# Rescheduling of the last layer-1 tiles, mask handling, LayerNorm statistics and low-rank routing across the engines

A Trainium2 kernel in raw Bass for eight cores, reviewed for correctness before it was run.

## The reference

~~~python
import numpy as np
import jax
import jax.numpy as jnp
def _softmax(x, axis=-1):
    return jax.nn.softmax(x, axis=axis)
def _gelu(x):
    return jax.nn.gelu(x, approximate=True)
def _silu(x):
    return jax.nn.silu(x)
def _sigmoid(x):
    return jax.nn.sigmoid(x)
def _layernorm(x, axis=-1, eps=1e-5):
    m = jnp.mean(x, axis=axis, keepdims=True)
    v = jnp.var(x, axis=axis, keepdims=True)
    return (x - m) / jnp.sqrt(v + eps)
def _scatter_add(tgt, idx, src, axis=0):
    return tgt.at[idx].add(src)
def _segment_sum(src, seg, n):
    return jax.ops.segment_sum(src, seg, n)
kernel_name = 'mk_seq_postln_d1_jaxref_4096_a33fb0'
def setup_inputs(seed: int = 0):
    np.random.seed(seed)
    _w = jnp.asarray
    def _L0_attn_setup():
        import jax, jax.numpy as jnp
        import numpy as np
        BH = 32
        BW = 32
        key = jax.random.key(seed)
        k1, k2, k3, k4 = jax.random.split(key, 4)
        B, S, K, N = (2, 2048, 4096, 4096)
        data = jax.random.normal(k1, (B, S, K), dtype=jnp.float32)
        weight = jax.random.normal(k2, (N, K), dtype=jnp.float32) * 0.02
        bias = jax.random.normal(k3, (N,), dtype=jnp.float32) * 0.02
        Nb, Kb = (N // BH, K // BW)
        block_on = jax.random.uniform(k4, (Nb, Kb)) < 0.3
        mask = jnp.repeat(jnp.repeat(block_on, BH, axis=0), BW, axis=1).astype(jnp.int32)
        return {'data': data, 'mask': mask, 'weight': weight, 'bias': bias}
    _L0_attn_in = _L0_attn_setup()
    def _L0_ffn_setup():
        import jax, jax.numpy as jnp
        import numpy as np
        E = 8
        R = 16
        TOP_K = 2
        SCALING = 32.0 / 16.0
        D_IN = 4096
        D_OUT = 4096
        key = jax.random.key(seed)
        ks = jax.random.split(key, 6)
        x = jax.random.normal(ks[0], (4, 2048, D_IN), jnp.float32)
        Wb = jax.random.normal(ks[1], (D_OUT, D_IN), jnp.float32) * 0.02
        bias = jax.random.normal(ks[2], (D_OUT,), jnp.float32) * 0.02
        Wr = jax.random.normal(ks[3], (E, D_IN), jnp.float32) * 0.01
        A = jax.random.normal(ks[4], (E, R, D_IN), jnp.float32) * (1.0 / np.sqrt(D_IN))
        Bm = jax.random.normal(ks[5], (E, D_OUT, R), jnp.float32) * 0.01
        return {'x': x, 'Wb': Wb, 'bias': bias, 'Wr': Wr, 'A': A, 'Bm': Bm}
    _L0_ffn_in = _L0_ffn_setup()
    _d = {
        "L0_attn_data": _L0_attn_in["data"],
        "L0_attn_mask": _L0_attn_in["mask"],
        "L0_attn_weight": _L0_attn_in["weight"],
        "L0_attn_bias": _L0_attn_in["bias"],
        "L0_ffn_Wb": _L0_ffn_in["Wb"],
        "L0_ffn_bias": _L0_ffn_in["bias"],
        "L0_ffn_Wr": _L0_ffn_in["Wr"],
        "L0_ffn_A": _L0_ffn_in["A"],
        "L0_ffn_Bm": _L0_ffn_in["Bm"],
    }
    _x0 = _d["L0_attn_data"]
    _d["L0_attn_data"] = jax.random.normal(jax.random.fold_in(jax.random.key(seed), 1), (4, 4096, 4096), dtype=_x0.dtype)
    del _x0
    return _d
def reference(L0_attn_data, L0_attn_mask, L0_attn_weight, L0_attn_bias, L0_ffn_Wb, L0_ffn_bias, L0_ffn_Wr, L0_ffn_A, L0_ffn_Bm):
    def _L0_attn_ref(data, mask, weight, bias):
        import jax, jax.numpy as jnp
        import numpy as np
        BH = 32
        BW = 32
        N, K = weight.shape
        Nb, Kb = (N // BH, K // BW)
        bm = mask.reshape(Nb, BH, Kb, BW).sum(axis=(1, 3)) > 0
        wb = weight.reshape(Nb, BH, Kb, BW) * bm[:, None, :, None].astype(weight.dtype)
        w = wb.reshape(N, K)
        out = jnp.einsum('bsk,nk->bsn', data, w) + bias
        return out
    def _L0_ffn_ref(x, Wb, bias, Wr, A, Bm):
        import jax, jax.numpy as jnp
        import numpy as np
        E = 8
        R = 16
        TOP_K = 2
        SCALING = 32.0 / 16.0
        D_IN = 4096
        D_OUT = 4096
        xf = x.reshape(-1, x.shape[-1])
        T = xf.shape[0]
        logits = xf @ Wr.T
        probs = jax.nn.softmax(logits, axis=-1)
        topk_p, topk_i = jax.lax.top_k(probs, TOP_K)
        topk_p = topk_p / jnp.sum(topk_p, axis=-1, keepdims=True)
        w = jnp.zeros((T, E), xf.dtype).at[jnp.arange(T)[:, None], topk_i].add(topk_p)
        h = jnp.einsum('ti,eri->ter', xf, A)
        lora = jnp.einsum('ter,te,eor->to', h, w, Bm) * SCALING
        base = xf @ Wb.T + bias
        out = (base + lora).reshape(*x.shape[:-1], D_OUT)
        return out
    x = L0_attn_data
    x = _layernorm(x + _L0_attn_ref(x, L0_attn_mask, L0_attn_weight, L0_attn_bias), axis=-1)
    x = _layernorm(x + _L0_ffn_ref(x, L0_ffn_Wb, L0_ffn_bias, L0_ffn_Wr, L0_ffn_A, L0_ffn_Bm), axis=-1)
    return x
~~~

## The kernel before

This version passed the check below.

~~~python
import contextlib
import numpy as np
import ml_dtypes
import concourse.bass as bass
import concourse.mybir as mybir
from concourse.bass_utils import run_bass_kernel_spmd
F32 = mybir.dt.float32
BF16 = mybir.dt.bfloat16
I32 = mybir.dt.int32
AX = mybir.AxisListType.X
ALU = mybir.AluOpType
AF = mybir.ActivationFunctionType
BF = ml_dtypes.bfloat16
D = 4096
KT = D // 128
T = 2048
TW = 512
NTC = T // TW
E = 8
R = 16
ER = E * R
EPS = 1e-5
NCORES = 8
NW = 4
WT = KT + 1
NB = 4
NST = 4
NXR = 4
NSQ = 2
NO = 4
GRP = 4
def make_units():
    u = [(0, n, tc) for tc in range(4) for n in range(GRP)]
    u += [(0, n, tc) for n in range(GRP, KT - GRP) for tc in range(4)]
    u += [(0, n, tc) for tc in range(4) for n in range(KT - GRP, KT)]
    u += [(1, n, tc) for tc in (0, 1) for n in range(GRP)]
    u += [(1, n, tc) for n in range(GRP, KT) for tc in (0, 1)]
    u += [(2, n, tc) for n in range(KT - GRP) for tc in (2, 3)]
    u += [(2, n, tc) for tc in (2, 3) for n in range(KT - GRP, KT)]
    return u
UNITS = make_units()
NO_OF = {u: i + 1 for i, u in enumerate(UNITS)}
L1_UNITS = 128
L2A_END = 192
NUNITS = len(UNITS)
def tile_no(ph, n):
    return ph * KT + n
LAST_OF_TILE = {}
for _i, (_ph, _n, _tc) in enumerate(UNITS):
    LAST_OF_TILE[tile_no(_ph, _n)] = _i + 1
def build_program():
    nc = bass.Bass("TRN2", target_bir_lowering=False,
                   dynamic_dma_scratch_size=8192)
    def dram_in(name, shape, dt=F32):
        return nc.dram_tensor(name, shape, dt, kind="ExternalInput").ap()
    xk = dram_in("xk", [NTC, 8, 128, 4 * TW])
    xr = dram_in("xr", [KT, NTC, 128, TW])
    mask = dram_in("mask", [KT, 128, 4096], I32)
    w0 = dram_in("w0", [KT, 128, KT * 128])
    wb = dram_in("wb", [KT, 128, WT * 128])
    ba = dram_in("ba", [128, KT])
    bf_ = dram_in("bf", [128, KT])
    wr = dram_in("wr", [128, KT * E])
    am = dram_in("am", [128, KT * ER])
    out = nc.dram_tensor("out", [NTC, KT, 128, TW], F32,
                         kind="ExternalOutput").ap()
    rdr = nc.dram_tensor("rdr", [NTC, KT, 128, TW], BF16, kind="Internal").ap()
    udr = nc.dram_tensor("udr", [2, KT, 128, TW], BF16, kind="Internal").ap()
    identc = nc.inline_tensor(np.eye(128, dtype=BF), name="identc").ap()
    onesc = nc.inline_tensor(np.ones((128, 128), dtype=np.float32),
                             name="onesc").ap()
    selm = np.zeros((128, E), dtype=np.float32)
    for j in range(4):
        selm[32 * j:32 * j + E] = np.eye(E, dtype=np.float32)
    selc = nc.inline_tensor(selm, name="selc").ap()
    with contextlib.ExitStack() as st:
        sem = lambda name: st.enter_context(nc.semaphore(name))
        sbuf = lambda name, shape, dt: st.enter_context(
            nc.sbuf_tensor(name, shape, dt))
        psum = lambda name: st.enter_context(
            nc.psum_tensor(name, [128, 512], F32))
        X = sbuf("X", [128, NTC * KT * TW], BF16)
        wt = [sbuf(f"wt{i}", [128, WT * 128], BF16) for i in range(NW)]
        ovA = sbuf("ovA", [128, 4096], BF16)
        ovB = sbuf("ovB", [128, 4096], BF16)
        mstg = [ovA[:, i * 2048:(i + 1) * 2048] for i in range(2)]
        at = ovA[:, :]
        ostg = [ovA[:, i * 1024:(i + 1) * 1024].bitcast(F32) for i in range(NO)]
        xres = [ovB[:, i * 1024:(i + 1) * 1024].bitcast(F32)
                for i in range(NXR)]
        g_t = ovB[:, 0:2048]
        wx = ovB[:, 2048:2560]
        wnx = ovB[:, 2560:3072]
        stg = [sbuf(f"stg{i}", [128, TW], BF16) for i in range(NST)]
        S1 = sbuf("S1", [128, T], F32)
        S2 = sbuf("S2", [128, T], F32)
        sq = [sbuf(f"sq{i}", [128, TW], F32) for i in range(NSQ)]
        tmp = sbuf("tmp", [128, 2 * TW], F32)
        rstd = sbuf("rstd", [128, TW], F32)
        nmr = sbuf("nmr", [128, TW], F32)
        lgT = sbuf("lgT", [128, TW], F32)
        ident = sbuf("ident", [128, 128], BF16)
        onesf = sbuf("onesf", [128, 128], F32)
        sel = sbuf("sel", [128, E], F32)
        bat = sbuf("bat", [128, KT], F32)
        bft = sbuf("bft", [128, KT], F32)
        wrt = sbuf("wrt", [128, KT * E + 24], BF16)
        bs = sbuf("bs", [128, 4], F32)
        q = sbuf("q", [128, 4], F32)
        m1 = sbuf("m1", [128, 4], F32)
        dlt = sbuf("dlt", [128, 4 * E], F32)
        exr = sbuf("exr", [128, 4 * E], F32)
        lm = sbuf("lm", [128, 4 * E], F32)
        m2 = sbuf("m2", [128, 4], F32)
        msk = sbuf("msk", [128, 4 * E], F32)
        wv = sbuf("wv", [128, 4 * E], F32)
        smr = sbuf("smr", [128, 4], F32)
        rsr = sbuf("rsr", [128, 4], F32)
        wn = sbuf("wn", [128, 4 * E], BF16)
        pm = [psum(f"pm{i}") for i in range(NB)]
        ph_ = psum("ph")
        plog = psum("plog")
        pstA = psum("pstA")
        pstB = psum("pstB")
        def xt(tc, kt):
            o = (tc * KT + kt) * TW
            return X[:, o:o + TW]
        def xpiece(tc, p):
            o = (tc * KT + 4 * p) * TW
            return X[:, o:o + 4 * TW]
        s_x = [[sem(f"s_x{tc}_{p}") for p in range(8)] for tc in range(NTC)]
        s_r = [[sem(f"s_r{tc}_{p}") for p in range(8)] for tc in range(NTC)]
        s_w = [sem(f"s_w{i}") for i in range(NW)]
        s_mask = [sem(f"s_mask{i}") for i in range(2)]
        s_xres = [sem(f"s_xres{i}") for i in range(NXR)]
        s_spill = [sem(f"s_spill{i}") for i in range(NST)]
        s_urel = [sem(f"s_urel{i}") for i in range(NST)]
        s_out = [sem(f"s_out{i}") for i in range(NO)]
        s_at = sem("s_at")
        s_wr = sem("s_wr")
        s_const = [sem(f"s_const{i}") for i in range(5)]
        s_zero = sem("s_zero")
        s_mred = sem("s_mred")
        s_wm = sem("s_wm")
        s_unit = sem("s_unit")
        s_evict = sem("s_evict")
        s_s1 = sem("s_s1")
        s_sq = sem("s_sq")
        s_s2 = sem("s_s2")
        s_st = sem("s_st")
        s_var = sem("s_var")
        s_ln = sem("s_ln")
        s_rstd = sem("s_rstd")
        s_x1 = sem("s_x1")
        s_h = sem("s_h")
        s_lg = sem("s_lg")
        s_lgc = sem("s_lgc")
        s_tok = sem("s_tok")
        s_dlt = sem("s_dlt")
        s_exp = sem("s_exp")
        s_wn = sem("s_wn")
        s_wexp = sem("s_wexp")
        s_wx = sem("s_wx")
        s_g = sem("s_g")
        s_fin = sem("s_fin")
        s_v = sem("s_v")
        block = st.enter_context(nc.Block())
        @block.gpsimd
        def _(g):
            def load_mask(n):
                for h in range(2):
                    k = 2 * n + h
                    if k >= 2:
                        g.wait_ge(s_mred, k - 1)
                    g.dma_start(mstg[h], mask[n, :, h * 2048:(h + 1) * 2048]
                                ).then_inc(s_mask[h], 16)
            def load_w(ph, n):
                i = tile_no(ph, n)
                if i >= NW:
                    g.wait_ge(s_unit, LAST_OF_TILE[i - NW])
                if ph == 0:
                    g.dma_start(wt[i % NW][:, 0:KT * 128], w0[n, :, :]
                                ).then_inc(s_w[i % NW], 16)
                else:
                    g.dma_start(wt[i % NW][:, :], wb[n, :, :]
                                ).then_inc(s_w[i % NW], 16)
            def load_x(tc, p):
                g.dma_start(xpiece(tc, p), xk[tc, p, :, :]
                            ).then_inc(s_x[tc][p], 16)
            load_mask(0)
            load_w(0, 0)
            for p in range(8):
                load_x(0, p)
            load_mask(1)
            load_w(0, 1)
            for p in range(4):
                load_x(1, p)
            load_mask(2)
            load_w(0, 2)
            for p in range(4, 8):
                load_x(1, p)
            load_mask(3)
            load_w(0, 3)
            for tc in (2, 3):
                for p in range(8):
                    load_x(tc, p)
            for n in range(GRP, KT):
                load_mask(n)
                load_w(0, n)
            g.wait_ge(s_mred, 2 * KT)
            g.dma_start(at, am).then_inc(s_at, 16)
            g.wait_ge(s_zero, 1)
            g.dma_start(wrt[:, 0:KT * E], wr).then_inc(s_wr, 16)
            for ph in (1, 2):
                for n in range(KT):
                    load_w(ph, n)
        @block.sync
        def _(sy):
            sy.dma_start(bat[:, :], ba).then_inc(s_const[0], 16)
            sy.dma_start(bft[:, :], bf_).then_inc(s_const[1], 16)
            sy.dma_start(ident[:, :], identc).then_inc(s_const[2], 16)
            sy.dma_start(onesf[:, :], onesc).then_inc(s_const[3], 16)
            sy.dma_start(sel[:, :], selc).then_inc(s_const[4], 16)
            def reload(tc):
                sy.wait_ge(s_unit, NO_OF[(0, KT - 1, tc)])
                for p in range(8):
                    for kt in range(4 * p, 4 * p + 4):
                        i = NO_OF[(0, kt, tc)] - 1
                        sy.wait_ge(s_spill[i % NST], 16 * (i // NST + 1))
                    sy.dma_start(
                        xpiece(tc, p).rearrange("p (k t) -> p k t", t=TW),
                        rdr[tc, 4 * p:4 * p + 4, :, :].transpose([1, 0, 2])
                    ).then_inc(s_r[tc][p], 16)
            for i in range(L1_UNITS):
                _ph, n, tc = UNITS[i]
                if i >= NXR:
                    sy.wait_ge(s_evict, i - NXR + 1)
                sy.dma_start(xres[i % NXR], xr[n, tc, :, :]
                             ).then_inc(s_xres[i % NXR], 16)
                for c in range(3):
                    if i + 1 - NXR == NO_OF[(0, KT - 1, c)]:
                        reload(c)
            reload(3)
            for k in range(64 + 64):
                if k < 64:
                    i = NO_OF[(1, k % KT, k // KT)] - 1
                    sy.wait_ge(s_spill[i % NST], 16 * (i // NST + 1))
                    if k >= NST:
                        sy.wait_ge(s_fin, k - NST + 1)
                    else:
                        sy.wait_ge(s_spill[k % NST], 16 * (L2A_END // NST))
                        sy.wait_ge(s_s1, L2A_END)
                        sy.wait_ge(s_sq, L2A_END)
                    sy.dma_start(stg[k % NST][:, :], udr[k // KT, k % KT, :, :]
                                 ).then_inc(s_urel[k % NST], 16)
                if k >= NST:
                    j = k - NST
                    sy.wait_ge(s_fin, j + 1)
                    sy.dma_start(out[j // KT, j % KT, :, :], ostg[j % NO]
                                 ).then_inc(s_out[j % NO], 16)
            for j in range(124, 128):
                sy.wait_ge(s_fin, j + 1)
                sy.dma_start(out[j // KT, j % KT, :, :], ostg[j % NO]
                             ).then_inc(s_out[j % NO], 16)
            for s in s_out:
                sy.wait_ge(s, 16 * 128 // NO)
        @block.tensor
        def _(t):
            def stats(k, tc):
                t.wait_ge(s_s1, NO_OF[(0, KT - 1, tc)] if k < 4 else
                          NO_OF[(1 if tc < 2 else 2, KT - 1, tc)])
                t.wait_ge(s_s2, NO_OF[(0, KT - 1, tc)] if k < 4 else
                          NO_OF[(1 if tc < 2 else 2, KT - 1, tc)])
                if k == 0:
                    t.wait_ge(s_const[3], 16)
                else:
                    t.wait_ge(s_var, k)
                t.matmul(pstA[:, :], onesf[:, :], S1[:, tc * TW:(tc + 1) * TW],
                         start=True, stop=True)
                t.matmul(pstB[:, :], onesf[:, :], S2[:, tc * TW:(tc + 1) * TW],
                         start=True, stop=True).then_inc(s_st, 1)
            def low_rank(tc):
                if tc == 0:
                    t.wait_ge(s_at, 16)
                    t.wait_ge(s_wr, 16)
                else:
                    t.wait_ge(s_g, tc)
                for kt in range(KT):
                    if kt % 2 == 0:
                        t.wait_ge(s_x1, tc * 16 + kt // 2 + 1)
                    mm = t.matmul(ph_[:, :], at[:, kt * ER:(kt + 1) * ER],
                                  xt(tc, kt), start=(kt == 0),
                                  stop=(kt == KT - 1))
                mm.then_inc(s_h, 1)
                for kt in range(KT):
                    j = kt % 4
                    mm = t.matmul(plog[32 * j:32 * j + 32, :],
                                  wrt[:, kt * E:kt * E + 32], xt(tc, kt),
                                  start=(kt < 4), stop=(kt >= KT - 4))
                mm.then_inc(s_lg, 1)
            def by_token(tc):
                if tc == 0:
                    t.wait_ge(s_const[4], 16)
                t.wait_ge(s_lgc, tc + 1)
                for b in range(4):
                    mm = t.matmul(pstA[:, b * E:(b + 1) * E],
                                  lgT[:, b * 128:(b + 1) * 128], sel[:, :],
                                  start=True, stop=True)
                mm.then_inc(s_tok, 1)
            def expand(tc):
                if tc == 0:
                    t.wait_ge(s_const[2], 16)
                t.wait_ge(s_wn, tc + 1)
                for b in range(4):
                    mm = t.matmul(plog[:, b * 128:(b + 1) * 128],
                                  wnx[:, b * ER:(b + 1) * ER], ident[:, :],
                                  start=True, stop=True)
                mm.then_inc(s_wexp, 1)
            for i, (ph, n, tc) in enumerate(UNITS):
                slot = tile_no(ph, n) % NW
                w = wt[slot]
                first = ph > 0 and n == 0
                if ph == 1 and n == 0:
                    low_rank(tc)
                if (ph, n, tc) == (2, 0, 2):
                    low_rank(2)
                    t.wait_ge(s_lgc, 3)
                if (ph, n, tc) == (2, 0, 3):
                    low_rank(3)
                if ph == 0:
                    t.wait_ge(s_wm, n + 1)
                else:
                    t.wait_ge(s_w[slot], 16 * (tile_no(ph, n) // NW + 1))
                if i >= NB:
                    t.wait_ge(s_evict, i - NB + 1)
                bank = pm[i % NB]
                for kt in range(KT):
                    if ph == 0 and n == 0 and kt % 4 == 0:
                        t.wait_ge(s_x[tc][kt // 4], 16)
                    mm = t.matmul(bank[:, :], w[:, kt * 128:(kt + 1) * 128],
                                  xt(tc, kt), start=(kt == 0),
                                  stop=(ph == 0 and kt == KT - 1))
                    if first and kt == 5:
                        by_token(tc)
                    if first and kt == 28:
                        expand(tc)
                if ph > 0:
                    if first:
                        t.wait_ge(s_g, tc + 1)
                    mm = t.matmul(bank[:, :], w[:, KT * 128:(KT + 1) * 128],
                                  g_t[:, tc * TW:(tc + 1) * TW],
                                  start=False, stop=True)
                mm.then_inc(s_unit, 1)
                no = i + 1
                if no == 117:
                    stats(0, 0)
                if no == 122:
                    stats(1, 1)
                if no == 135:
                    stats(2, 2)
                if no == 144:
                    stats(3, 3)
                if no == 195:
                    stats(4, 0)
                if no == 212:
                    stats(5, 1)
                if no == 253:
                    stats(6, 2)
            stats(7, 3)
        @block.vector
        def _(v):
            vn = [0]
            def step(inst):
                inst.then_inc(s_v, 1)
                vn[0] += 1
                v.wait_ge(s_v, vn[0])
            def mask_tile(n):
                for h in range(2):
                    v.wait_ge(s_mask[h], 16 * (n + 1))
                    v.tensor_reduce(
                        bs[:, 2 * h:2 * h + 2].unsqueeze(2),
                        mstg[h].rearrange("p (b e) -> p b e", e=1024),
                        AX, ALU.add).then_inc(s_mred, 1)
                v.wait_ge(s_mred, 2 * n + 2)
                step(v.tensor_scalar(q[:, :], bs[:, :], 0.0, None, ALU.is_gt))
                slot = n % NW
                v.wait_ge(s_w[slot], 16 * (n // NW + 1))
                w = wt[slot][:, 0:KT * 128].rearrange("p (k m) -> p k m", m=128)
                for b in range(4):
                    wsl = w[:, :, b * 32:(b + 1) * 32]
                    mm = v.tensor_scalar(wsl, wsl, q[:, b:b + 1], None, ALU.mult)
                    if b < 3:
                        mm.then_inc(s_v, 1)
                        vn[0] += 1
                    else:
                        v.wait_ge(s_v, vn[0])
                        mm.then_inc(s_wm, 1)
            def evict(i):
                ph, n, tc = UNITS[i]
                bank = pm[i % NB]
                v.wait_ge(s_unit, i + 1)
                if ph == 2:
                    dst = xt(tc - 2, n)
                else:
                    dst = stg[i % NST][:, :]
                    if i >= NST:
                        v.wait_ge(s_s1, i - NST + 1)
                        v.wait_ge(s_sq, i - NST + 1)
                        v.wait_ge(s_spill[i % NST], 16 * (i // NST))
                if ph == 0:
                    v.wait_ge(s_xres[i % NXR], 16 * (i // NXR + 1))
                    v.scalar_tensor_tensor(
                        dst, bank[:, :], bat[:, n:n + 1], xres[i % NXR],
                        ALU.add, ALU.add).then_inc(s_evict, 1)
                else:
                    v.scalar_tensor_tensor(
                        dst, bank[:, :], bft[:, n:n + 1], xt(tc, n),
                        ALU.add, ALU.add).then_inc(s_evict, 1)
                sl = slice(tc * TW, (tc + 1) * TW)
                v.wait_ge(s_evict, i + 1)
                v.wait_ge(s_s1, i)
                if n == 0:
                    v.tensor_copy(S1[:, sl], dst).then_inc(s_s1, 1)
                else:
                    v.tensor_tensor(S1[:, sl], S1[:, sl], dst,
                                    ALU.add).then_inc(s_s1, 1)
                v.wait_ge(s_sq, i + 1)
                v.wait_ge(s_s2, i)
                if n == 0:
                    v.tensor_copy(S2[:, sl], sq[i % NSQ][:, :]
                                  ).then_inc(s_s2, 1)
                else:
                    v.tensor_tensor(S2[:, sl], S2[:, sl], sq[i % NSQ][:, :],
                                    ALU.add).then_inc(s_s2, 1)
            def moments(k):
                v.wait_ge(s_st, k + 1)
                if k > 4:
                    v.wait_ge(s_fin, (k - 4) * KT)
                step(v.tensor_scalar(nmr[:, :], pstA[:, :], 1.0 / D, None,
                                     ALU.mult))
                step(v.tensor_tensor(tmp[:, 0:TW], nmr[:, :], nmr[:, :],
                                     ALU.mult))
                step(v.scalar_tensor_tensor(rstd[:, :], pstB[:, :], 1.0 / D,
                                            tmp[:, 0:TW], ALU.mult,
                                            ALU.subtract))
                v.tensor_scalar(rstd[:, :], rstd[:, :], 0.0, EPS,
                                ALU.max, ALU.add).then_inc(s_var, 1)
                v.wait_ge(s_rstd, k + 1)
                step(v.tensor_tensor(nmr[:, :], nmr[:, :], rstd[:, :],
                                     ALU.mult))
            def normalise(tc, p):
                if p % 2 == 0:
                    v.wait_ge(s_r[tc][p // 2], 16)
                o = (tc * KT + 2 * p) * TW
                xs = X[:, o:o + 2 * TW].rearrange("p (k t) -> p k t", t=TW)
                ts = tmp[:, :].rearrange("p (k t) -> p k t", t=TW)
                step(v.tensor_tensor(
                    ts, xs,
                    rstd[:, :].unsqueeze(1).broadcast_to([128, 2, TW]),
                    ALU.mult))
                v.tensor_tensor(
                    xs, ts, nmr[:, :].unsqueeze(1).broadcast_to([128, 2, TW]),
                    ALU.subtract).then_inc(s_x1, 1)
                v.wait_ge(s_x1, tc * 16 + p + 1)
            def copy_logits(tc):
                v.wait_ge(s_lg, tc + 1)
                if tc:
                    v.wait_ge(s_tok, tc)
                v.tensor_copy(lgT[:, :], plog[:, :]).then_inc(s_lgc, 1)
            def route(tc):
                v.wait_ge(s_tok, tc + 1)
                lg = pstA[:, 0:4 * E].rearrange("p (b e) -> p b e", e=E)
                d3 = dlt[:, :].rearrange("p (b e) -> p b e", e=E)
                lm3 = lm[:, :].rearrange("p (b e) -> p b e", e=E)
                wv3 = wv[:, :].rearrange("p (b e) -> p b e", e=E)
                wide = lambda a: a[:, :].unsqueeze(2).broadcast_to([128, 4, E])
                step(v.reduce_max(m1[:, :].unsqueeze(2), lg, axis=AX))
                v.tensor_tensor(d3, lg, wide(m1), ALU.subtract
                                ).then_inc(s_dlt, 1)
                v.wait_ge(s_dlt, tc + 1)
                step(v.tensor_scalar(lm[:, :], dlt[:, :], 0.0, -1e30,
                                     ALU.is_ge, ALU.mult))
                step(v.tensor_tensor(lm[:, :], lm[:, :], dlt[:, :], ALU.add))
                step(v.reduce_max(m2[:, :].unsqueeze(2), lm3, axis=AX))
                step(v.tensor_tensor(
                    msk[:, :].rearrange("p (b e) -> p b e", e=E), d3, wide(m2),
                    ALU.is_ge))
                v.wait_ge(s_exp, tc + 1)
                step(v.tensor_tensor(wv[:, :], exr[:, :], msk[:, :], ALU.mult))
                step(v.reduce_sum(smr[:, :].unsqueeze(2), wv3, axis=AX))
                step(v.reciprocal(rsr[:, :], smr[:, :]))
                step(v.scalar_tensor_tensor(
                    wn[:, :].rearrange("p (b e) -> p b e", e=E), wv3, 2.0,
                    wide(rsr), ALU.mult, ALU.mult))
                if tc:
                    v.wait_ge(s_wexp, tc)
                v.tensor_copy(
                    wnx.rearrange("p (c r) -> p c r", r=R),
                    wn[:, :].unsqueeze(2).broadcast_to([128, 4 * E, R])
                ).then_inc(s_wn, 1)
            def weigh(tc):
                v.wait_ge(s_wx, tc + 1)
                v.wait_ge(s_h, tc + 1)
                v.tensor_tensor(g_t[:, tc * TW:(tc + 1) * TW], ph_[:, :], wx,
                                ALU.mult).then_inc(s_g, 1)
            def final(j):
                tc, n = j // KT, j % KT
                if tc < 2:
                    v.wait_ge(s_urel[j % NST], 16 * (j // NST + 1))
                    src = stg[j % NST][:, :]
                else:
                    src = xt(tc - 2, n)
                if j == 0:
                    v.wait_ge(s_h, 4)
                if j >= NO:
                    v.wait_ge(s_out[j % NO], 16 * (j // NO))
                step(v.tensor_tensor(ostg[j % NO], src, rstd[:, :], ALU.mult))
                v.tensor_tensor(ostg[j % NO], ostg[j % NO], nmr[:, :],
                                ALU.subtract).then_inc(s_fin, 1)
            v.memset(wrt[:, KT * E:KT * E + 24], 0.0).then_inc(s_zero, 1)
            v.wait_ge(s_const[0], 16)
            v.wait_ge(s_const[1], 16)
            fin = 0
            for i, (ph, n, tc) in enumerate(UNITS):
                no = i + 1
                if ph == 0 and tc == 0 and n < GRP:
                    mask_tile(n)
                if ph > 0 and n == 0:
                    if ph == 1 and tc == 0:
                        normalise(1, 14)
                        normalise(1, 15)
                    copy_logits(tc)
                    route(tc)
                    weigh(tc)
                evict(i)
                if no <= 4 * (KT - GRP) - 2 and no >= 14 and (no + 2) % 4 == 0 \
                        and (no + 2) // 4 < KT - GRP:
                    mask_tile((no + 2) // 4)
                if no in (108, 110, 112, 114):
                    mask_tile(KT - GRP + (no - 108) // 2)
                if no == 117:
                    moments(0)
                if 118 <= no <= 123:
                    for p in range(3 * (no - 118), min(16, 3 * (no - 117))):
                        normalise(0, p)
                if no == 123:
                    moments(1)
                if 124 <= no <= 128:
                    for p in range(3 * (no - 124), min(14, 3 * (no - 123))):
                        normalise(1, p)
                if no == 135:
                    moments(2)
                if 136 <= no <= 143:
                    normalise(2, 2 * (no - 136))
                    normalise(2, 2 * (no - 136) + 1)
                if no == 144:
                    moments(3)
                if 145 <= no <= 152:
                    normalise(3, 2 * (no - 145))
                    normalise(3, 2 * (no - 145) + 1)
                if no == 195:
                    moments(4)
                if no == 212:
                    moments(5)
                if 196 <= no <= 211 or 213 <= no <= 228:
                    final(fin)
                    final(fin + 1)
                    fin += 2
                if no == 253:
                    moments(6)
                if 254 <= no <= 255:
                    for _ in range(4):
                        final(fin)
                        fin += 1
            while fin < 96:
                final(fin)
                fin += 1
            moments(7)
            while fin < 128:
                final(fin)
                fin += 1
        @block.scalar
        def _(sc):
            from concourse.hw_specs import get_activation_tables
            for idx, (nm, funcs) in enumerate(
                    get_activation_tables(nc.m.arch).items()):
                if nm == "natural_log_exp_and_others":
                    sc.add_instruction(mybir.InstLoadActFuncSet(
                        name=nc.get_next_instruction_name(),
                        act_func_set_id=idx, ins=[], outs=[]))
                    break
            def deviation(k):
                sc.wait_ge(s_var, k + 1)
                sc.activation(rstd[:, :], rstd[:, :], AF.Ln).then_inc(s_ln, 1)
                sc.wait_ge(s_ln, k + 1)
                sc.activation(rstd[:, :], rstd[:, :], AF.Exp, scale=-0.5
                              ).then_inc(s_rstd, 1)
            def exponentials(tc):
                sc.wait_ge(s_dlt, tc + 1)
                sc.activation(exr[:, :], dlt[:, :], AF.Exp).then_inc(s_exp, 1)
                sc.wait_ge(s_wexp, tc + 1)
                if tc:
                    sc.wait_ge(s_g, tc)
                sc.activation(wx, plog[:, :], AF.Copy).then_inc(s_wx, 1)
            for i, (ph, n, tc) in enumerate(UNITS):
                no = i + 1
                if ph > 0 and n == 0:
                    exponentials(tc)
                src = xt(tc - 2, n) if ph == 2 else stg[i % NST][:, :]
                sc.wait_ge(s_evict, no)
                if i >= NSQ:
                    sc.wait_ge(s_s2, i - NSQ + 1)
                sc.activation(sq[i % NSQ][:, :], src, AF.Square
                              ).then_inc(s_sq, 1)
                if ph == 0:
                    sc.dma_start(rdr[tc, n, :, :], src
                                 ).then_inc(s_spill[i % NST], 16)
                if ph == 1:
                    sc.dma_start(udr[tc, n, :, :], src
                                 ).then_inc(s_spill[i % NST], 16)
                if no in (117, 123, 135, 144, 195, 212, 253):
                    deviation((117, 123, 135, 144, 195, 212, 253).index(no))
            deviation(7)
    return nc
def kernel(L0_attn_data, L0_attn_mask, L0_attn_weight, L0_attn_bias,
           L0_ffn_Wb, L0_ffn_bias, L0_ffn_Wr, L0_ffn_A, L0_ffn_Bm):
    f32 = lambda a: np.asarray(a, dtype=np.float32)
    cont = np.ascontiguousarray
    x = f32(L0_attn_data).reshape(NCORES, NTC, TW, D)
    w0 = f32(L0_attn_weight).reshape(KT, 128, 128, 32).transpose(0, 2, 3, 1)
    mask = np.asarray(L0_attn_mask, dtype=np.int32).reshape(
        KT, 4, 32, 128, 32).transpose(0, 3, 1, 2, 4)
    wb = f32(L0_ffn_Wb).reshape(KT, 128, KT, 128).transpose(0, 3, 2, 1)
    bm = f32(L0_ffn_Bm).reshape(E, KT, 128, R).transpose(1, 0, 3, 2)
    wb = np.concatenate([wb, bm.reshape(KT, ER, 1, 128)], axis=2)
    common = {
        "mask": cont(mask.reshape(KT, 128, 4096)),
        "w0": cont(w0.reshape(KT, 128, KT * 128)),
        "wb": cont(wb.reshape(KT, 128, WT * 128)),
        "ba": cont(f32(L0_attn_bias).reshape(KT, 128).T),
        "bf": cont(f32(L0_ffn_bias).reshape(KT, 128).T),
        "wr": cont(f32(L0_ffn_Wr).reshape(E, KT, 128).transpose(2, 1, 0)
                   .reshape(128, KT * E)),
        "am": cont(f32(L0_ffn_A).reshape(ER, KT, 128).transpose(2, 1, 0)
                   .reshape(128, KT * ER)),
    }
    in_maps = []
    for c in range(NCORES):
        m = dict(common)
        xc = x[c]
        m["xk"] = cont(xc.reshape(NTC, TW, 128, 8, 4).transpose(0, 3, 2, 4, 1)
                       .reshape(NTC, 8, 128, 4 * TW))
        m["xr"] = cont(xc.reshape(NTC, TW, KT, 128).transpose(2, 0, 3, 1))
        in_maps.append(m)
    nc = build_program()
    res = run_bass_kernel_spmd(nc, in_maps, core_ids=list(range(NCORES)))
    shards = [np.asarray(r["out"]).transpose(0, 3, 1, 2).reshape(T, D)
              for r in res.results]
    full = np.concatenate(shards, axis=0)
    return full.reshape(L0_attn_data.shape[0], L0_attn_data.shape[1], D)
~~~

## The change

The change aims to shorten the tensor engine's stalls around the layer boundary. The last four weight tiles of token blocks 2 and 3 are interleaved, so weight slots free earlier. Statistics matmuls move into the middle of a unit, and mask summing is separated from weight clearing with a double-buffered `q`. Routing for blocks 2 and 3 moves into phase 1, at unit indices 165 and 172. For blocks 0 and 1 the low-rank matmul of the first unit is deferred to the end of the second, so the routing chain hides behind more matmuls.

~~~diff
--- before.py
+++ after.py
@@ -31,17 +31,31 @@
 GRP = 4
 def make_units():
     u = [(0, n, tc) for tc in range(4) for n in range(GRP)]
     u += [(0, n, tc) for n in range(GRP, KT - GRP) for tc in range(4)]
-    u += [(0, n, tc) for tc in range(4) for n in range(KT - GRP, KT)]
+    u += [(0, n, tc) for tc in (0, 1) for n in range(KT - GRP, KT)]
+    u += [(0, n, tc) for n in range(KT - GRP, KT) for tc in (2, 3)]
     u += [(1, n, tc) for tc in (0, 1) for n in range(GRP)]
     u += [(1, n, tc) for n in range(GRP, KT) for tc in (0, 1)]
     u += [(2, n, tc) for n in range(KT - GRP) for tc in (2, 3)]
     u += [(2, n, tc) for tc in (2, 3) for n in range(KT - GRP, KT)]
     return u
 UNITS = make_units()
 NO_OF = {u: i + 1 for i, u in enumerate(UNITS)}
 L1_UNITS = 128
+STATS_AT = (117, 121, 135, 144, 195, 212, 253)
+SUM_AT = {4 * n - 4: n for n in range(GRP, KT - GRP)}
+SUM_AT.update({107: KT - 4, 109: KT - 3, 111: KT - 2, 113: KT - 1})
+CLEAR_AT = {4 * n - 2: n for n in range(GRP, KT - GRP)}
+CLEAR_AT.update({108: KT - 4, 110: KT - 3, 112: KT - 2, 114: KT - 1})
+LOW_RANK_AT = {165: 2, 172: 3}
+NORM_AT = {}
+for _p in range(16):
+    NORM_AT.setdefault(118 + _p // 2, []).append((0, _p))
+    NORM_AT.setdefault(136 + _p // 2, []).append((2, _p))
+    NORM_AT.setdefault(145 + _p // 2, []).append((3, _p))
+for _p in range(4):
+    NORM_AT.setdefault(126 + _p // 2, []).append((1, _p))
 L2A_END = 192
 NUNITS = len(UNITS)
 def tile_no(ph, n):
     return ph * KT + n
@@ -105,9 +119,9 @@
         bat = sbuf("bat", [128, KT], F32)
         bft = sbuf("bft", [128, KT], F32)
         wrt = sbuf("wrt", [128, KT * E + 24], BF16)
         bs = sbuf("bs", [128, 4], F32)
-        q = sbuf("q", [128, 4], F32)
+        q = [sbuf(f"q{i}", [128, 4], F32) for i in range(2)]
         m1 = sbuf("m1", [128, 4], F32)
         dlt = sbuf("dlt", [128, 4 * E], F32)
         exr = sbuf("exr", [128, 4 * E], F32)
         lm = sbuf("lm", [128, 4 * E], F32)
@@ -236,11 +250,12 @@
                 if i >= NXR:
                     sy.wait_ge(s_evict, i - NXR + 1)
                 sy.dma_start(xres[i % NXR], xr[n, tc, :, :]
                              ).then_inc(s_xres[i % NXR], 16)
-                for c in range(3):
+                for c in range(2):
                     if i + 1 - NXR == NO_OF[(0, KT - 1, c)]:
                         reload(c)
+            reload(2)
             reload(3)
             for k in range(64 + 64):
                 if k < 64:
                     i = NO_OF[(1, k % KT, k // KT)] - 1
@@ -315,19 +330,24 @@
                     mm = t.matmul(plog[:, b * 128:(b + 1) * 128],
                                   wnx[:, b * ER:(b + 1) * ER], ident[:, :],
                                   start=True, stop=True)
                 mm.then_inc(s_wexp, 1)
+            def lora(i):
+                ph, n, tc = UNITS[i]
+                w = wt[tile_no(ph, n) % NW]
+                t.matmul(pm[i % NB][:, :], w[:, KT * 128:(KT + 1) * 128],
+                         g_t[:, tc * TW:(tc + 1) * TW],
+                         start=False, stop=True).then_inc(s_unit, 1)
+            routed = None
             for i, (ph, n, tc) in enumerate(UNITS):
                 slot = tile_no(ph, n) % NW
                 w = wt[slot]
-                first = ph > 0 and n == 0
                 if ph == 1 and n == 0:
                     low_rank(tc)
-                if (ph, n, tc) == (2, 0, 2):
-                    low_rank(2)
-                    t.wait_ge(s_lgc, 3)
-                if (ph, n, tc) == (2, 0, 3):
-                    low_rank(3)
+                    routed = (tc, i)
+                if i in LOW_RANK_AT:
+                    low_rank(LOW_RANK_AT[i])
+                    routed = (LOW_RANK_AT[i], i)
                 if ph == 0:
                     t.wait_ge(s_wm, n + 1)
                 else:
                     t.wait_ge(s_w[slot], 16 * (tile_no(ph, n) // NW + 1))
@@ -339,57 +359,53 @@
                         t.wait_ge(s_x[tc][kt // 4], 16)
                     mm = t.matmul(bank[:, :], w[:, kt * 128:(kt + 1) * 128],
                                   xt(tc, kt), start=(kt == 0),
                                   stop=(ph == 0 and kt == KT - 1))
-                    if first and kt == 5:
-                        by_token(tc)
-                    if first and kt == 28:
-                        expand(tc)
-                if ph > 0:
-                    if first:
+                    if routed and i == routed[1] and kt == 16:
+                        by_token(routed[0])
+                    if routed and i == routed[1] + 1 and kt == 8:
+                        expand(routed[0])
+                    if kt == 16 and i + 1 in STATS_AT:
+                        k = STATS_AT.index(i + 1)
+                        stats(k, k % 4)
+                if ph == 0:
+                    mm.then_inc(s_unit, 1)
+                elif ph == 1 and n == 0:
+                    pass
+                elif ph == 1 and n == 1 and routed[1] == i - 1:
+                    t.wait_ge(s_g, tc + 1)
+                    lora(i - 1)
+                    lora(i)
+                else:
+                    if (ph, n) == (2, 0):
                         t.wait_ge(s_g, tc + 1)
-                    mm = t.matmul(bank[:, :], w[:, KT * 128:(KT + 1) * 128],
-                                  g_t[:, tc * TW:(tc + 1) * TW],
-                                  start=False, stop=True)
-                mm.then_inc(s_unit, 1)
-                no = i + 1
-                if no == 117:
-                    stats(0, 0)
-                if no == 122:
-                    stats(1, 1)
-                if no == 135:
-                    stats(2, 2)
-                if no == 144:
-                    stats(3, 3)
-                if no == 195:
-                    stats(4, 0)
-                if no == 212:
-                    stats(5, 1)
-                if no == 253:
-                    stats(6, 2)
+                    lora(i)
             stats(7, 3)
         @block.vector
         def _(v):
             vn = [0]
             def step(inst):
                 inst.then_inc(s_v, 1)
                 vn[0] += 1
                 v.wait_ge(s_v, vn[0])
-            def mask_tile(n):
+            def sum_mask(n):
                 for h in range(2):
                     v.wait_ge(s_mask[h], 16 * (n + 1))
                     v.tensor_reduce(
                         bs[:, 2 * h:2 * h + 2].unsqueeze(2),
                         mstg[h].rearrange("p (b e) -> p b e", e=1024),
                         AX, ALU.add).then_inc(s_mred, 1)
                 v.wait_ge(s_mred, 2 * n + 2)
-                step(v.tensor_scalar(q[:, :], bs[:, :], 0.0, None, ALU.is_gt))
+                step(v.tensor_scalar(q[n % 2][:, :], bs[:, :], 0.0, None,
+                                     ALU.is_gt))
+            def clear_weights(n):
                 slot = n % NW
                 v.wait_ge(s_w[slot], 16 * (n // NW + 1))
                 w = wt[slot][:, 0:KT * 128].rearrange("p (k m) -> p k m", m=128)
                 for b in range(4):
                     wsl = w[:, :, b * 32:(b + 1) * 32]
-                    mm = v.tensor_scalar(wsl, wsl, q[:, b:b + 1], None, ALU.mult)
+                    mm = v.tensor_scalar(wsl, wsl, q[n % 2][:, b:b + 1], None,
+                                         ALU.mult)
                     if b < 3:
                         mm.then_inc(s_v, 1)
                         vn[0] += 1
                     else:
@@ -523,42 +539,42 @@
             fin = 0
             for i, (ph, n, tc) in enumerate(UNITS):
                 no = i + 1
                 if ph == 0 and tc == 0 and n < GRP:
-                    mask_tile(n)
-                if ph > 0 and n == 0:
-                    if ph == 1 and tc == 0:
-                        normalise(1, 14)
-                        normalise(1, 15)
-                    copy_logits(tc)
-                    route(tc)
-                    weigh(tc)
+                    sum_mask(n)
+                    clear_weights(n)
+                if ph == 1 and n == 0 and tc == 0:
+                    for p in (4, 5, 6):
+                        normalise(1, p)
+                    copy_logits(0)
+                    normalise(1, 7)
+                    route(0)
+                    weigh(0)
+                if ph == 1 and n == 0 and tc == 1:
+                    copy_logits(1)
+                    route(1)
+                    weigh(1)
+                if i in LOW_RANK_AT:
+                    copy_logits(LOW_RANK_AT[i])
+                    route(LOW_RANK_AT[i])
+                    weigh(LOW_RANK_AT[i])
                 evict(i)
-                if no <= 4 * (KT - GRP) - 2 and no >= 14 and (no + 2) % 4 == 0 \
-                        and (no + 2) // 4 < KT - GRP:
-                    mask_tile((no + 2) // 4)
-                if no in (108, 110, 112, 114):
-                    mask_tile(KT - GRP + (no - 108) // 2)
-                if no == 117:
-                    moments(0)
-                if 118 <= no <= 123:
-                    for p in range(3 * (no - 118), min(16, 3 * (no - 117))):
-                        normalise(0, p)
-                if no == 123:
+                if no in SUM_AT:
+                    sum_mask(SUM_AT[no])
+                if no in CLEAR_AT:
+                    clear_weights(CLEAR_AT[no])
+                if no in STATS_AT and STATS_AT.index(no) in (0, 2, 3):
+                    moments(STATS_AT.index(no))
+                if no == 125:
+                    for q_ in NORM_AT[no]:
+                        normalise(*q_)
                     moments(1)
-                if 124 <= no <= 128:
-                    for p in range(3 * (no - 124), min(14, 3 * (no - 123))):
-                        normalise(1, p)
-                if no == 135:
-                    moments(2)
-                if 136 <= no <= 143:
-                    normalise(2, 2 * (no - 136))
-                    normalise(2, 2 * (no - 136) + 1)
-                if no == 144:
-                    moments(3)
-                if 145 <= no <= 152:
-                    normalise(3, 2 * (no - 145))
-                    normalise(3, 2 * (no - 145) + 1)
+                elif no in NORM_AT:
+                    for q_ in NORM_AT[no]:
+                        normalise(*q_)
+                if 129 <= no <= 132:
+                    normalise(1, 2 * (no - 129) + 8)
+                    normalise(1, 2 * (no - 129) + 9)
                 if no == 195:
                     moments(4)
                 if no == 212:
                     moments(5)
@@ -603,10 +619,12 @@
                     sc.wait_ge(s_g, tc)
                 sc.activation(wx, plog[:, :], AF.Copy).then_inc(s_wx, 1)
             for i, (ph, n, tc) in enumerate(UNITS):
                 no = i + 1
-                if ph > 0 and n == 0:
+                if ph == 1 and n == 0:
                     exponentials(tc)
+                if i in LOW_RANK_AT:
+                    exponentials(LOW_RANK_AT[i])
                 src = xt(tc - 2, n) if ph == 2 else stg[i % NST][:, :]
                 sc.wait_ge(s_evict, no)
                 if i >= NSQ:
                     sc.wait_ge(s_s2, i - NSQ + 1)
@@ -617,10 +635,12 @@
                                  ).then_inc(s_spill[i % NST], 16)
                 if ph == 1:
                     sc.dma_start(udr[tc, n, :, :], src
                                  ).then_inc(s_spill[i % NST], 16)
-                if no in (117, 123, 135, 144, 195, 212, 253):
-                    deviation((117, 123, 135, 144, 195, 212, 253).index(no))
+                if no in STATS_AT and no != 121:
+                    deviation(STATS_AT.index(no))
+                if no == 125:
+                    deviation(1)
             deviation(7)
     return nc
 def kernel(L0_attn_data, L0_attn_mask, L0_attn_weight, L0_attn_bias,
            L0_ffn_Wb, L0_ffn_bias, L0_ffn_Wr, L0_ffn_A, L0_ffn_Bm):
~~~

## The check

The check is the build for the chip, then a run in the instruction-level simulator with its race detector on. The run must end, and the outputs must be finite and agree with the reference within bounds. The ways it can end:

A. it passes
B. a data race: two accesses to the same memory (SBUF, PSUM or DRAM) that nothing orders, a PSUM bank conflict among them
C. a semaphore race: a wait that different increments can meet, or an increment or clear that is not ordered with a wait and can change what the wait sees
D. deadlock or hang: instructions wait on each other for ever, whether the build finds the cycle, the simulator stops, or the run times out
E. NaN or inf turns up in an output or on the way
F. wrong values: finite, but they differ from the reference by more than the check allows
G. a read of memory that was never written or still holds another tile's data, or an access out of bounds
H. the build refuses the kernel: no space, an operand or instruction that the hardware rules do not allow, or a check of the builder such as low-precision accumulation
I. the chip stops the program with an error

## The review, before the run

New numbering: (0,28..31,0) are units 113–116 and (0,28..31,1) are 117–120. Blocks 2 and 3 then alternate over 121–128. Phase 1 starts at 129 and 133, pairs run from 137 to 192, and phase 2 starts at 193.

**Least trusted place: the deferred `lora` at the start of phase 1.**
- Index 128 issues no `s_unit` increment. Index 129 runs `expand(0)` at kt 8, waits `s_g >= 1`, then issues `lora(128)` and `lora(129)`, so `s_unit` reaches 129 and 130 in order.
- Before that, index 129 needs only `s_evict >= 126` and tile 33, whose load waits for unit 124.
- The vector engine sits before `evict(128)` in `route(0)` and `weigh(0)`. These need `s_tok` from index 128, `s_exp`, and `s_wx` after the expand. None of them needs `s_unit` 129, so there is no cycle.
- Indices 132 and 133 repeat this. `low_rank(1)` needs `s_x1` 32, reached after `evict(131)`, and `lora(131)` has already released that eviction.
- The two open accumulations are in `pm[0]` and `pm[1]`. The PSUM page limits the clearing by a group's first matmul to its own bank, so neither disturbs the other. Tile 32 is replaced only after `s_unit` 133.

**Routing at 165 and 172.**
- `low_rank(2)` needs `s_g` 2 and `s_x1` 48 (vector unit 143). `low_rank(3)` needs `s_g` 3 and `s_x1` 64 (unit 152).
- The vector and scalar engines test the same `LOW_RANK_AT` indices, so the `s_lg`, `s_lgc`, `s_tok`, `s_dlt` and `s_wexp` counts stay in step.
- `plog`, `ph_` and `wx` reuse is guarded by `s_g`, `wnx` by `s_wexp`, and `lgT` by `s_tok`.
- The `g_t` column slices are disjoint. `at` survives until `final(0)`, which waits `s_h` 4.

**`pstA` and `pstB`.**
- `stats(1)` at unit 121 waits `s_var >= 1`. `moments(1)` reads at vector unit 125.
- `by_token(0)` waits `s_lgc` 1, which follows that read. `stats(2)` at 135 follows `expand(1)`, which waited `s_wn` 2. `by_token(2)` follows `moments(3)` through `s_lgc` 3. `stats(4)` follows `expand(3)`.

**Mid-unit statistics.** They wait for evictions 116, 120, 127, 128, 191, 192 and 252 inside units 117, 121, 135, 144, 195, 212 and 253. None waits on its own unit. The scalar engine runs `deviation(1)` at 125, matching `moments(1)`.

**`rstd`, `nmr` and `s_x1` order.**
- Block 0 is normalised over 118–125, before `moments(1)`.
- Block 1 runs pieces 0–3 at 126–127, 4–7 before `evict(128)`, and 8–15 at 129–132, before `moments(2)` at 135.
- Blocks 2 and 3 run over 136–143 and 145–152. The absolute waits `tc * 16 + p + 1` are therefore met in order.

**Mask split.**
- `SUM_AT` and `CLEAR_AT` give sum(n) at 4n-4 and clear(n) at 4n-2. The tail is 107/108 through 113/114.
- Clear(31) at 114 precedes unit 116, its first use.
- `q[n % 2]` is rewritten only by sum(n+2), after clear(n+1). The last read and next write are on one engine, with that engine's own waits on later instructions, such as `s_evict` in `evict`, between them, as with the old single `q`.
- Sum(n) needs the mask load queued behind weight load n-1. For n=31 that waits for unit 108, well before 113.

**Reloads.** Blocks 0 and 1 match at sync indices 119 and 123. Blocks 2 and 3 reload after the loop, waiting `s_unit` 127 and 128. All `xres` loads are issued by then. Spill thresholds come from `NO_OF`, and each staging slot has one spill in flight.

**Phase 2.** X(2) and X(3) were ordered for the tensor engine by the phase 1 low-rank passes. `evict(192)` overwrites X(0) after `s_unit` 193, when every phase 1 read is done. The removed `t.wait_ge(s_lgc, 3)` is covered by `by_token(2)`.

**Space and numerics.** Named SBUF tensors total about 218.5 KB per partition. The SBUF page gives 224 KiB active, so less the 8 KiB scratch there is room for one more 16-byte `q`. The arithmetic and its order within each sum are unchanged.

Chances: A 89%, B 4%, C 1%, D 3%, E 0.5%, F 1%, G 0.5%, H 1%, I 0%.
Forecast: A.

## The result

The version passed the check. It also gave the right result on a Trainium2 chip.

## An earlier try

An earlier version of this change deadlocked:

~~~text
DeadlockException: Deadlock detected!
simulate(): machine quiescent with 5 timeline(s) still parked — deadlock:
  core 0 I-12779: parked on SemWait { wait: SyncWait { sync_type: semaphore, id: 148, ant_name: Some("s_r2_0"), wait_mode: sem_ge_imm, wait_value: Some(16), wait_reg: None }, receive_overhead_ns: 11 }
  core 0 I-15308: parked on SemWait { wait: SyncWait { sync_type: semaphore, id: 197, ant_name: Some("s_evict"), wait_mode: sem_ge_imm, wait_value: Some(137), wait_reg: None }, receive_overhead_ns: 4 }
  core 0 I-288: parked on SemWait { wait: SyncWait { sync_type: semaphore, id: 196, ant_name: Some("s_unit"), wait_mode: sem_ge_imm, wait_value: Some(142), wait_reg: None }, receive_overhead_ns: 8 }
  core 0 I-6243: parked on SemWait { wait: SyncWait { sync_type: semaphore, id: 197, ant_name: Some("s_evict"), wait_mode: sem_ge_imm, wait_value: Some(137), wait_reg: None }, receive_overhead_ns: 12 }
  core 0 I-779: parked on SemWait { wait: SyncWait { sync_type: semaphore, id: 174, ant_name: Some("s_spill0"), wait_mode: sem_ge_imm, wait_value: Some(768), wait_reg: None }, receive_overhead_ns: 0 }
[cut]
~~~

From that version to this one:

~~~diff
--- before.py
+++ after.py
@@ -251,9 +251,10 @@
                     sy.wait_ge(s_evict, i - NXR + 1)
                 sy.dma_start(xres[i % NXR], xr[n, tc, :, :]
                              ).then_inc(s_xres[i % NXR], 16)
-                for c in range(3):
+                for c in range(2):
                     if i + 1 - NXR == NO_OF[(0, KT - 1, c)]:
                         reload(c)
+            reload(2)
             reload(3)
             for k in range(64 + 64):
                 if k < 64:
~~~

## Why

The earlier try shows one place where the change was fragile. It differs from the passing version only in where block 2 is reloaded.

**Reload of block 2.** Before the change, `(0, 31, 2)` was unit 124. The sync loop's largest value of `i + 1 - NXR` is 127 + 1 - 4 = 124, so the test matched on its last trip. The new order alternates blocks 2 and 3 over units 121 to 128, which makes `(0, 31, 2)` unit 127. The loop can never reach 127, so with `range(3)` the sync engine never issued `reload(2)`. It went on to `reload(3)` and then to the output loop.

The parked waits agree with this.
- The vector engine runs `normalise(2, 0)` after `evict(135)`, so it stops at `s_r2_0 >= 16` with 136 evictions done.
- The tensor engine at index 140 waits `s_evict` for 140 - 4 + 1 = 137. The scalar engine at index 136 also waits for 137.
- The weight loader wants `s_unit` 142, the last unit of tile 38, before it loads tile 42.
- The sync engine is in the output loop at k = 0. It waits for 16 * (192 // 4) = 768 on `s_spill0`, which needs spills that follow later evictions.

In code order, the sync wait stands after the only place that could have called `reload(2)`. The vector engine therefore waited for an increment that no remaining instruction would make, and the other four waited on its progress. Now `reload(2)` follows the loop. It waits for `s_unit` 127, the last read of the raw block, and every `xres` load has been issued by then.

**Deferred low-rank matmul.** Index 128 leaves its group in `pm[0]` open with no `s_unit` increment. Index 129 waits `s_g`, then runs `lora(i - 1)` before `lora(i)`, so counts 129 and 130 belong to the right banks. The Trainium skill's PSUM page says that a first matmul clears the written bits of its own bank only, so opening `pm[1]` leaves `pm[0]` alone. Swapping the two calls would let `evict(128)` read an unfinished sum (not run).

**`rstd` and `nmr` for block 1.** `stats(1)` runs inside unit 121, but block 0 is still being normalised until 125. `moments(1)` comes after the last block 0 pieces at `if no == 125:`, and the scalar engine runs `deviation(1)` at the same number. If the scalar engine ran it at 121, it would wait for `s_var` 2. The vector engine, on its way to 125, would wait in `evict(121)` for `s_sq` 122. That would be a deadlock (not run).

**Moved routing.** The tensor, vector and scalar engines all key on `LOW_RANK_AT`. `low_rank(tc)` waits `s_g` for the previous block, so `ph_`, `plog` and `wx` have been consumed before they are rewritten. Moving the scalar engine's index 165 alone to 166 would deadlock: it would wait for `s_evict` 166 while the vector engine, in `route(2)` before `evict(165)`, waits for `s_exp` 3 (not run).

**Mask split.** Sums and clears strictly alternate: 4n-4 then 4n-2, and 107/108 to 113/114 at the end. Clear 31 at 114 precedes unit 116, its first use.

The evidence does not settle whether the second `q` is needed. With this alternation one would seem to be enough. No timing is shown, so the gain in speed is open too.

## On a chip

This version also gave the right result on a Trainium2 chip, so the functional question is answered for that run. The check counts a PSUM bank conflict as a data race, and the run passed with the race detector on; on a chip, the PSUM page says, two engines on one bank and quadrant at once raise an error and can corrupt data. That one chip run covers every timing rests on nothing shown.

## The review in hindsight

The forecast of A was right. The step closest to the real danger was "Blocks 0 and 1 match at sync indices 119 and 123. Blocks 2 and 3 reload after the loop, waiting `s_unit` 127 and 128." It put numbers on the loop's equality test under the new unit order, and the earlier try shows that this is where the change could fail.

The review ranked the deferred `lora` as least trusted and closed it by naming what index 129 needs and what the vector engine needs before `evict(128)`. That reasoning holds. The reload got one short paragraph, with no mention that block 2's old number, 124, was exactly the last value the loop could match. No counting error that affects the verdict was found.

## What to carry to other kernels

When a change reorders a work list, recompute every number derived from it and check each equality test against the range its loop can reach. A test that once matched on the last trip can silently stop matching, and the missing increment can then show up as a deadlock on another engine. In a deadlock report, look first for a waiter whose producer has already passed the place where it should have signalled; the other parked engines may only be waiting behind it.
